# A change to a kernel

A Trainium2 kernel in raw Bass for eight cores. Each change is traced through the code before it is run; then its result is given, and at the end why.

## The inputs

From the reference program:

~~~python
kernel_name = 'mk_adaln_d1_jaxref_2048_691d61'
~~~

The reference program's inputs, by name, type and shape, before any split over the cores:

~~~text
L0_attn_x: float32 [4, 2048, 2048]
L0_attn_Wq: float32 [2048, 2048]
L0_attn_Wk: float32 [2048, 2048]
L0_attn_Wv: float32 [2048, 2048]
L0_attn_Wg: float32 [2048, 48]
L0_attn_Wo: float32 [2048, 2048]
L0_ffn_w_gating: float32 [2, 2048, 8192]
L0_ffn_w_linear: float32 [8192, 2048]
L0_c: float32 [4, 2048]
L0_wmod: float32 [2048, 12288]
~~~

## The kernel

This version passes the check below. Parts that the changes do not touch are left out, as marked.

~~~python
import numpy as np
import ml_dtypes
import concourse.bass as bass
import concourse.mybir as mybir
from concourse.bass_utils import run_bass_kernel_spmd
F32 = mybir.dt.float32
BF16 = mybir.dt.bfloat16
U8 = mybir.dt.uint8
ALU = mybir.AluOpType
AF = mybir.ActivationFunctionType
AX = mybir.AxisListType
BF = ml_dtypes.bfloat16
H, HD, D, NT, OT = 16, 128, 2048, 2048, 1024
NDC = 16
NHC = 64
KAPPA = float(HD) ** -0.5
INVIS = -2097152.0
THR_MIN = -1048576.0
CUR = 4194304.0
KEEP = 2.0 ** 127
EPS = 1e-5
def _cmp_row(b):
    return 32 * (b // 8) + 16 + b % 8
def _blocks(s):
    own = [2 * j + s for j in range(8)]
    oth = [2 * j for j in range(8)] if s == 1 else [15] + [2 * j - 1 for j in range(1, 8)]
    return own, oth
def _perm_ids(s):
    own, oth = _blocks(s)
    return np.concatenate([np.arange(b * 128, b * 128 + 128) for b in own + oth])
def _consts_for_parity(s):
# ... lines 32 to 37 left out
    c["cosk"] = np.tile(ck, (2, 1)).astype(BF)
# ... lines 39 to 56 left out
    Z = np.zeros((128, 128), np.float32)
# ... lines 58 to 62 left out
MOD_ORDER = [x for dc in range(16) for x in (16 + dc, dc)] + list(range(32, 96))
def _stage(ins):
    x = np.asarray(ins["L0_attn_x"], dtype=np.float32)
    def f32(n):
        return np.asarray(ins[n], np.float32)
# ... lines 68 to 107 left out
SLOTS = _slots()
NSL = len(SLOTS)
LAST_OF_G = {max(i for i, s in enumerate(SLOTS) if s[0] == g): g for g in range(2)}
BAND = {5 * g + k: [(jl, a, 8 * a + jl) for jl, a in b]
        for g in range(2) for k, b in enumerate([[(0, 0)], [(0, 1)], [(1, 0), (3, 0)],
                                                 [(1, 1), (3, 1)], [(2, 0), (2, 1)]])}
BSEQ = {p: k for k, p in enumerate(sorted(BAND))}
TRI_SEQ = {p: k for k, p in enumerate(p for p in sorted(BAND) if BAND[p][0][1] == 0)}
PV_AT = {4: [("W", 0), ("W", 1), ("W", 2), ("W", 3)], 5: [("W", 4), ("D", 0), ("D", 1)],
         6: [("D", 2), ("D", 3)], 7: [("D", 4)],
         9: [("W", 5), ("W", 6)], 10: [("W", 7), ("W", 8), ("W", 9)],
         11: [("D", 5), ("D", 6)], 12: [("D", 7), ("D", 8)], 13: [("D", 9), ("D", 10)],
         14: [("D", 11), ("D", 12)], 15: [("D", 13)], 16: [("D", 14)], 17: [("D", 15)],
         18: [("D", 16)], 19: [("D", 17)]}
G_END = {0: 7, 1: 19}
PV_FIRST = {3: [("W", 0), ("W", 1)], 4: [("W", 2), ("W", 3)], 5: [("W", 4)],
            7: [("D", 0), ("D", 1)], 8: [("D", 2), ("D", 3), ("D", 4)],
            10: [("W", 5), ("W", 6)], 11: [("W", 7), ("W", 8), ("W", 9)],
            12: [("D", 5), ("D", 6)], 13: [("D", 7), ("D", 8)], 14: [("D", 9), ("D", 10)],
            15: [("D", 11), ("D", 12)], 16: [("D", 13), ("D", 14)], 17: [("D", 15)],
            18: [("D", 16)], 19: [("D", 17)]}
G_END_FIRST = {0: 8, 1: 19}
MASK_AT = {}
for _p in range(NSL):
    MASK_AT.setdefault((2, 3, 4, 4, 5, 6, 7, 8)[_p] if _p < 8 else _p, []).append(_p)
MASK_FIRST = {5: [0], 6: [1, 2], 7: [3, 4], 8: [5, 6, 7, 8]}
MASK_FIRST.update({p: [p] for p in range(9, NSL)})
NP, NM = 8, 8
N_MM = {"Q": 16, "K": 16, "V": 64}
COST = {"Q": 1.0, "K": 1.0, "V": 0.26}
LATE_V = [("V", H - 1, 1), ("V", H - 1, 3)]
LATE_SLOTS = 5
def _long_tiles(h):
    n = h + 1
    if n == H:
        return LATE_V
    qk = [("Q", n, 0), ("Q", n, 1), ("K", n, 0), ("K", n, 1), ("K", n, 2), ("K", n, 3)]
    if n == H - 1:
        return qk + [("V", n, 0), ("V", n, 2)]
    return qk + [("V", n, 0), ("V", n, 1), ("V", n, 2), ("V", n, 3)]
def _small_at(h):
    n = h + 1
    at = {1 if h < H - 1 else LATE_SLOTS + 1: [("VC", h, 0)], 11: [("OT", h, 0)]}
    if h < 12:
        at[6 if h else 8] = [("MG", h, 0)]
        at[9 if h else 12] = [("MG", h, 1)]
    if h == 0:
        at[3] = [("T", 0, 0), ("T", 0, 1)]
    if h >= 1:
        at[5] = [("OT", h - 1, 1)]
    if n < H:
        at[14] = [("SC", n, 0)]
        at[17] = [("T", n, 0), ("T", n, 1)]
    return at
MG_OF = [("MG", c * 24 // 64 // 2, c * 24 // 64 % 2) for c in range(64)]
MG_BLOCKS = {t: [c for c in range(64) if MG_OF[c] == t] for t in MG_OF}
def _pace(h):
    tiles = _long_tiles(h)
    slow = 2 if h == H - 2 else 1
    costs = [COST[t[0]] * (slow if t[0] == "V" else 1) for t in tiles for _ in range(N_MM[t[0]])]
    ends = [int(x) for x in np.cumsum([N_MM[t[0]] for t in tiles])]
    total = sum(costs)
    nsl = NSL if h < H - 1 else LATE_SLOTS
    counts, done_at, i, acc = [], {}, 0, 0.0
    for p in range(NSL):
        n0 = i
        while i < len(costs) and (acc < total * (p + 1) / nsl - 1e-6 or p >= nsl - 1):
            acc += costs[i]
            i += 1
        counts.append(i - n0)
        done_at[p] = [t for t, en in zip(tiles, ends) if n0 < en <= i]
    return counts, done_at
PACE = [_pace(h) for h in range(H)]
SMALL = [_small_at(h) for h in range(H)]
def _tiles_at(h, p):
    small = SMALL[h].get(p, [])
    return ([t for t in small if t[0] == "T"] + PACE[h][1][p] +
            [t for t in small if t[0] != "T"])
START_TILES = [("Q", 0, 0), ("Q", 0, 1), ("K", 0, 0), ("K", 0, 1), ("K", 0, 2), ("K", 0, 3),
               ("V", 0, 0), ("V", 0, 1), ("GT", 0, 0), ("V", 0, 2), ("V", 0, 3),
               ("SC", 0, 0)]
PE_ORDER = list(START_TILES)
for _h in range(H):
    for _p in range(NSL):
        PE_ORDER.append(("S", _h, _p))
        PE_ORDER += _tiles_at(_h, _p)
PE_ORDER.append(("OT", H - 1, 1))
F_TILES = [t for t in PE_ORDER if t[0] != "S"]
F_NO = {t: i for i, t in enumerate(F_TILES)}
ACT_KINDS = ("Q", "K", "V", "VC", "OT", "T", "GT", "SC")
DVE_KINDS = ("MG", "SC")
ACT_NO, DVE_NO = {}, {}
for _t in F_TILES:
    if _t[0] in ACT_KINDS:
        ACT_NO[_t] = len(ACT_NO) + 1
    if _t[0] in DVE_KINDS:
        DVE_NO[_t] = len(DVE_NO) + 1
START_BANK = {("K", 0, 0): 0, ("K", 0, 1): 1, ("K", 0, 2): 2, ("K", 0, 3): 3,
              ("Q", 0, 0): 4, ("Q", 0, 1): 5}
F_BANK, F_BEFORE = {}, {}
_kf, _ks, _held = 0, 0, {}
for _t in PE_ORDER:
    if _t in START_BANK:
        F_BANK[_t] = START_BANK[_t]
    elif _t[0] in ("Q", "K", "V"):
        F_BANK[_t] = 6 + _kf % 2
        _kf += 1
    else:
        F_BANK[_t] = 4 + _ks % 2
        _ks += 1
    F_BEFORE[_t] = _held.get(F_BANK[_t])
    _held[F_BANK[_t]] = _t
def _rope_pos(h):
    return {7: [0], 10: [1], 13: [2]} if h < H - 1 else {}
WO_EARLY, WO_FROM = 6, 12
WO_COUNT = [0 if p < WO_FROM else WO_EARLY * 16 * (p - WO_FROM + 1) // (NSL - WO_FROM)
            - WO_EARLY * 16 * (p - WO_FROM) // (NSL - WO_FROM) for p in range(NSL)]
_cum = [sum(WO_COUNT[:p + 1]) for p in range(NSL)]
WO_DONE = {p: [u for u in range(WO_EARLY) if (_cum[p - 1] if p else 0) < 16 * (u + 1) <= _cum[p]]
           for p in range(NSL)}
_ot = F_BANK[("OT", H - 1, 1)]
WO_BANK = [6 + u % 2 if u < 8 else (9 - _ot, _ot, 6, 7)[u % 4] for u in range(32)]
WO_PRIOR = [max([v for v in range(u) if WO_BANK[v] == WO_BANK[u]], default=None) for u in range(32)]
STAT_AT = {}
_v = 0
for _u in range(8, 32):
    STAT_AT[_u] = []
    for _ in range(2):
        if _v <= _u - 2:
            STAT_AT[_u].append(_v)
            _v += 1
STAT_AT[32] = list(range(_v, 32))
UP_ORDER = [(hc, hf) for hf in range(2) for hc in range(4)] + \
           [(hc, hf) for hc in range(4, NHC) for hf in range(2)]
UP_NO = {u: k for k, u in enumerate(UP_ORDER)}
MOD_SLOT = [i % 8 for i in range(32)] + [(0, 1, 8, 9)[i % 4] for i in range(64)]
MOD_AFTER = {3: 0, 6: 1, 9: 2, 12: 3, 15: 4}
MOD_VAL, MOD_PRIOR = [], []
_cnt, _lastin = {}, {}
for _i, _s in enumerate(MOD_SLOT):
    _cnt[_s] = _cnt.get(_s, 0) + 16
    MOD_VAL.append(_cnt[_s])
    MOD_PRIOR.append(_lastin.get(_s))
    _lastin[_s] = _i
def build_nc():
    nc = bass.Bass("TRN2", target_bir_lowering=False)
    def din(name, shape, dt=F32):
        return nc.dram_tensor(name, list(shape), dt, kind="ExternalInput").ap()
    xtok = din("xtok", (NT, D))
    xoT = din("xoT", (128, NDC, OT))
    wqkv = din("wqkv", (H, 128, 3, NDC, 128))
    wo = din("wo", (NDC, 128, NDC, 128))
    wg = din("wg", (128, NDC, 48))
    wu = din("wu", (NHC, 128, 2, NDC, 128))
    wl = din("wl", (NDC, 128, NHC, 128))
    wmod = din("wmod", (96, 128, NDC, 128))
    cT = din("cT", (128, 16))
    cos_c = din("cosk", (128, NT), BF16)
    sin_c = din("sink", (128, NT), BF16)
    ident_c = din("ident", (128, 128), BF16)
    am_c = din("ameans", (128, 256), BF16)
    cmpadd_c = din("cmpadd", (128, 256), BF16)
# ... lines 270 to 272 left out
    outT = nc.dram_tensor("outT", [D, OT], F32, kind="ExternalOutput").ap()
    x2_dr = nc.dram_tensor("x2_dr", [128, NDC, OT], F32, kind="Internal").ap()
# ... lines 275 to 293 left out
    init_rdy = sem("init_rdy")
    f_full, f_evA, f_evV = sem("f_full"), sem("f_evA"), sem("f_evV")
    s_full, p_rdy, p_used = sem("s_full"), sem("p_rdy"), sem("p_used")
    pw_rdy, pw_used, tri_k = sem("pw_rdy"), sem("pw_used"), sem("tri_k")
# ... lines 298 to 300 left out
    pc_rdy, rank_k, tin_rdy = sem("pc_rdy"), sem("rank_k"), sem("tin_rdy")
    wo_ps, x2_rdy, x2b_rdy, sq_rdy, sq_free = (
        sem("wo_ps"), sem("x2_rdy"), sem("x2b_rdy"), sem("sq_rdy"), sem("sq_free"))
    mod2_k, mod2_rdy, var_k, var_rdy, ln2_a, rstd_rdy, mr_rdy = (
        sem("mod2_k"), sem("mod2_rdy"), sem("var_k"), sem("var_rdy"), sem("ln2_a"),
        sem("rstd_rdy"), sem("mr_rdy"))
    t1_k, t2_rdy, h2_rdy = sem("t1_k"), sem("t2_rdy"), sem("h2_rdy")
    up_ps, gel_rdy, act_rdy = sem("up_ps"), sem("gel_rdy"), sem("act_rdy")
    dn_ps, wl_used, res_rdy = sem("dn_ps"), sem("wl_used"), sem("res_rdy")
    AMAX = 210688
    arena = nc.alloc_sbuf_tensor("ARENA", [128, AMAX], U8)
    PS = nc.alloc_psum_tensor("PS", [128, 8, 512], F32)
    def V_(off, shape, dt):
        per = int(np.prod(shape[1:])) * mybir.dt.size(dt)
        assert off % 32 == 0 and off + per <= AMAX, (off, per)
        ap = arena[0:shape[0], off:off + per].bitcast(dt)
        if len(shape) > 2:
            names = [f"d{i}" for i in range(1, len(shape))]
            ap = ap.rearrange("p (" + " ".join(names) + ") -> p " + " ".join(names),
                              **{n: shape[i + 1] for i, n in enumerate(names)})
        return ap
    A, B, C, DD = 0, 65536, 131072, 163840
# ... lines 323 to 360 left out
    PW = V_(SC0 + 10496, [128, 4, 2, 128], BF16)
    SM = SC0 + 12800
# ... lines 363 to 375 left out
    XN_OFF = [B + 12288, B + 16384, B + 20480, B + 57472]
    xn = [V_(o, [128, D], BF16) for o in XN_OFF]
    WM_OFF = [DD + 16384 + 4096 * i for i in range(4)] + [B + 45184, B + 28672, B + 49280, B + 53376]
    WM_OFF += [C + 12288, C + 28672]
    wm_sb = [V_(o, [128, NDC, 128], BF16) for o in WM_OFF]
    WO_OFF = [DD + 16384, DD + 20480, A, A + 4096] + [A + 4096 * dc for dc in range(4, NDC)]
# ... lines 382 to 395 left out
    WL_OFF = [DD + 8192 * i for i in range(4)] + [C + 8192 * i for i in range(4)]
    wl_sb = [V_(o, [128, 32, 128], BF16) for o in WL_OFF]
    x2r = V_(SC0, [128, 2, OT], F32)
    def act_at(hc):
        return act_lo[:, hc, :] if hc < 32 else act_hi[:, hc - 32, :]
    def bank(b):
        return PS[:, b, :]
    OALL = PS[:, 0:4, :]
    NF = len(F_TILES)
    def sync_program(e):
        e.dma_start(out=csb, in_=cT).then_inc(c0_ld, 16)
        e.dma_start(out=ident, in_=ident_c).then_inc(c0_ld, 16)
        def load_x(t):
            if t >= 4:
                e.wait_ge(xn_rdy, t - 3)
            e.dma_start(out=x_sb[:, t % 4, :], in_=xtok[t * 128:(t + 1) * 128, :]
                        ).then_inc(x_ld[t % 4], 16)
# ... lines 413 to 418 left out
        def load_xo(dc):
            e.dma_start(out=x2[:, dc, :], in_=xoT[:, dc, :]).then_inc(xo_ld[dc], 16)
        def swap(p):
            h, i = p // 3, p % 3
            second = ("Q", h, 1) if i == 0 else ("K", h, 2 * i - 1)
            e.wait_ge(f_evA, ACT_NO[second])
            if p >= 2:
                e.wait_ge(rope_done, p - 1)
            e.dma_start(out=swp[0:64, p % 2, :], in_=raw[64:128, p % 2, :]
                        ).then_inc(sw_ld[p % 2], 16)
            e.dma_start(out=swp[64:128, p % 2, :], in_=raw[0:64, p % 2, :]
                        ).then_inc(sw_ld[p % 2], 16)
        for h in range(H):
            if h == H - 1:
                e.wait_ge(f_full, F_NO[("V", H - 2, 3)] + 1)
                for dc in range(3):
                    load_xo(dc)
            for i in range(3):
                swap(3 * h + i)
        e.wait_ge(f_full, F_NO[("V", H - 1, 3)] + 1)
        for dc in range(3, 6):
            load_xo(dc)
# ... lines 441 to 444 left out
        load_xo(8)
        e.wait_ge(f_full, NF)
        for dc in range(9, NDC):
            load_xo(dc)
        for u in range(32):
            hf, dc = u // 16, u % 16
            e.wait_ge(x2_rdy, u + 1)
            e.dma_start(out=x2_dr[:, dc, hf * 512:(hf + 1) * 512],
                        in_=x2[:, dc, hf * 512:(hf + 1) * 512]).then_inc(x2_st, 16)
        e.wait_ge(x2_st, 32 * 16)
        e.wait_ge(h2_rdy, 32)
        outv = outT.rearrange("(c p) t -> p c t", p=128)
        def load_x2r(dc):
            if dc >= 2:
                e.wait_ge(out_st[dc % 2], 16 * (dc // 2))
            e.dma_start(out=x2r[:, dc % 2, :], in_=x2_dr[:, dc, :]).then_inc(x2r_ld[dc % 2], 16)
        load_x2r(0)
        load_x2r(1)
        for dc in range(NDC):
            e.wait_ge(res_rdy, 2 * dc + 2)
            e.dma_start(out=outv[:, dc, :], in_=x2r[:, dc % 2, :]).then_inc(out_st[dc % 2], 16)
            if dc + 2 < NDC:
                load_x2r(dc + 2)
        e.wait_ge(out_st[0], 16 * 8)
        e.wait_ge(out_st[1], 16 * 8)
    def gpsimd_program(e):
        def load_mod(c):
            if c >= 36:
                e.wait_ge(f_full, F_NO[MG_OF[c - 36]] + 1)
            elif MOD_PRIOR[c] is not None:
                e.wait_ge(gm_done, MOD_PRIOR[c] + 1)
            e.dma_start(out=wm_sb[MOD_SLOT[c]], in_=wmod[c]).then_inc(wm_ld[MOD_SLOT[c]], 16)
        def load_qkv(h):
            for part in range(3):
                e.dma_start(out=wqkv_sb[:, h % 2, part], in_=wqkv[h, :, part]
                            ).then_inc(w_ld[h % 2][part], 16)
        for c in range(8):
            load_mod(c)
        load_qkv(0)
        e.dma_start(out=wg_sb, in_=wg).then_inc(wg_ld, 16)
        for c in range(8, 32):
            load_mod(c)
        e.wait_ge(xt_full, 64)
        e.wait_ge(rope_done, 2)
        load_qkv(1)
        for c in MG_BLOCKS[("MG", 0, 0)] + MG_BLOCKS[("MG", 0, 1)]:
            load_mod(32 + c)
        for h in range(H):
            if h + 2 < H:
                e.wait_ge(f_full, F_NO[("V", h, 3)] + 1)
                e.wait_ge(rope_done, 3 * h + 6)
                load_qkv(h + 2)
            for c in MG_BLOCKS.get(("MG", h + 1, 0), []) + MG_BLOCKS.get(("MG", h + 1, 1), []):
                load_mod(32 + c)
        def load_wo(dc):
            e.dma_start(out=wo_sb[dc], in_=wo[dc]).then_inc(wo_ld[dc], 16)
        e.wait_ge(f_full, F_NO[MG_OF[63]] + 1)
        for dc in range(2):
            load_wo(dc)
        e.wait_ge(f_full, F_NO[("V", H - 1, 3)] + 1)
        for dc in range(2, NDC):
            load_wo(dc)
        def load_up(hc):
            e.dma_start(out=wu_sb[:, hc % 4], in_=wu[hc]).then_inc(wu_ld[hc % 4], 16)
        e.wait_ge(rope_done, 3 * H)
        load_up(0)
        e.wait_ge(f_full, NF)
        load_up(1)
        e.wait_ge(wo_ps, 18)
        load_up(2)
        load_up(3)
        def load_down(u):
            dc, part = u // 2, u % 2
            e.dma_start(out=wl_sb[u % 8], in_=wl[dc, :, part * 32:(part + 1) * 32, :]
                        ).then_inc(wl_ld[u % 8], 16)
        for hc in range(4, NHC):
            e.wait_ge(up_ps, UP_NO[(hc - 4, 1)] + 1)
            load_up(hc)
        for u in range(4):
            e.wait_ge(up_ps, UP_NO[(60 + u, 1)] + 1)
            load_down(u)
        for u in range(4, 32):
            if u >= 8 and u % 2 == 0:
                e.wait_ge(wl_used, (u - 8) // 2 + 1)
            elif u >= 8:
                e.wait_ge(dn_ps, u - 7)
            load_down(u)
    def tensor_program(e):
        def bank_free(t):
            b = F_BEFORE[t]
            if b is not None and b[0] == "S":
                e.wait_ge(p_rdy, b[1] * NSL + b[2] + 1)
            if b in ACT_NO:
                e.wait_ge(f_evA, ACT_NO[b])
            if b in DVE_NO:
                e.wait_ge(f_evV, DVE_NO[b])
        def proj_tile(t):
            kind, n, i = t
            bank_free(t)
            part = 0 if kind == "Q" else 1
            e.wait_ge(w_ld[n % 2][part], 16 * (n // 2 + 1))
            for dc in range(NDC):
                mm = e.matmul(bank(F_BANK[t]), wqkv_sb[:, n % 2, part, dc, :],
                              hT[:, dc, i * 512:(i + 1) * 512],
                              start=(dc == 0), stop=(dc == NDC - 1))
                if dc == NDC - 1:
                    mm.then_inc(f_full, 1)
                yield mm
        def v_tile(t):
            _, n, i = t
            bank_free(t)
            e.wait_ge(w_ld[n % 2][2], 16 * (n // 2 + 1))
            for k in range(4):
                c = 4 * i + k
                for dc in range(NDC):
                    mm = e.matmul(bank(F_BANK[t])[:, k * 128:(k + 1) * 128],
                                  hT[:, dc, c * 128:(c + 1) * 128],
                                  wqkv_sb[:, n % 2, 2, dc, :],
                                  start=(dc == 0), stop=(dc == NDC - 1))
                    if k == 3 and dc == NDC - 1:
                        mm.then_inc(f_full, 1)
                    yield mm
        def vc_tile(t):
            h = t[1]
            bank_free(t)
            e.wait_ge(f_evA, ACT_NO[("V", h, 3)])
            for c in range(16):
                mm = e.matmul(bank(F_BANK[t])[:, 0:128], am[:, 118 - _cmp_row(2 * c):246 - _cmp_row(2 * c)],
                              V_sb[:, h % 2, c, 0:128], start=(c == 0), stop=(c == 15))
                if c == 15:
                    mm.then_inc(f_full, 1)
                yield mm
        def ot_tile(t):
            _, h, g = t
            bank_free(t)
            for jl in range(4):
                e.wait_ge(cmb, 8 * h + 4 * g + jl + 1)
                mm = e.matmul(bank(F_BANK[t])[:, jl * 128:(jl + 1) * 128],
                              o_sb[:, g, jl, :], ident, start=True, stop=True)
                if jl == 3:
                    mm.then_inc(f_full, 1)
                yield mm
        def sc_tile(t):
            n = t[1]
            bank_free(t)
            e.wait_ge(kc_rdy, 2 * n + 2)
            for j in range(8):
                yield e.matmul(bank(F_BANK[t])[:, j * 32:(j + 1) * 32],
                               Q_sb[:, n % 2, j * 128:(j + 1) * 128], kcmp[:, n % 2, :],
                               start=(j == 0), stop=False)
            yield e.matmul(bank(F_BANK[t])[:, 0:256], ident, cmpadd,
                           start=False, stop=True).then_inc(f_full, 1)
        def t_tile(t):
            _, n, i = t
            bank_free(t)
            e.wait_ge(tin_rdy, 3 * n + 3)
            for k in range(4):
                mm = e.matmul(bank(F_BANK[t])[:, k * 128:(k + 1) * 128],
                              Tin[:, 4 * i + k, :], ident, start=True, stop=True)
                if k == 3:
                    mm.then_inc(f_full, 1)
                yield mm
        def mg_tile(t):
            bank_free(t)
            blocks = MG_BLOCKS[t]
            for k, c in enumerate(blocks):
                e.wait_ge(wm_ld[MOD_SLOT[32 + c]], MOD_VAL[32 + c])
                for dc in range(NDC):
                    mm = e.matmul(bank(F_BANK[t])[:, k:k + 1], wm_sb[MOD_SLOT[32 + c]][:, dc, :],
                                  silu[:, dc:dc + 1], start=(dc == 0), stop=(dc == NDC - 1))
                    if k == len(blocks) - 1 and dc == NDC - 1:
                        mm.then_inc(f_full, 1)
                    yield mm
        def wo_tile(u):
# ... lines 619 to 632 left out
            for ec in range(NDC):
                mm = e.matmul(bank(WO_BANK[u]), wo_sb[dc][:, ec, :], oT[:, hf, ec, :],
                              start=(ec == 0), stop=(ec == NDC - 1))
                if ec == NDC - 1:
                    mm.then_inc(wo_ps, 1)
                yield mm
        TILE = {"Q": proj_tile, "K": proj_tile, "V": v_tile, "VC": vc_tile, "OT": ot_tile,
                "SC": sc_tile, "T": t_tile, "MG": mg_tile}
        def xt_tile(t):
            e.wait_ge(xn_rdy, t + 1)
            for i in range(4):
                b = 4 * t + i
                if b >= 6 and b % 2 == 0:
                    e.wait_ge(xt_evA, (b - 6) // 2 + 1)
                elif b >= 6:
# ... lines 648 to 654 left out
        def gemv(dc):
            if dc >= 2:
                e.wait_ge(mod_ev, 2 * (dc - 1))
            for a in range(2):
                c = 2 * dc + a
                e.wait_ge(wm_ld[MOD_SLOT[c]], MOD_VAL[c])
                for kc in range(NDC):
                    mm = e.matmul(bank(6 + dc % 2)[:, a:a + 1], wm_sb[MOD_SLOT[c]][:, kc, :],
                                  silu[:, kc:kc + 1], start=(kc == 0), stop=(kc == NDC - 1))
                mm.then_inc(gm_done, 1)
# ... lines 665 to 673 left out
        for dc in range(NDC):
# ... lines 675 to 680 left out
            for t in START_TILES[0:6]:
# ... lines 682 to 685 left out
                if dc == NDC - 1:
                    mm.then_inc(f_full, 1)
        e.wait_ge(mod_ev, 32)
        for t in START_TILES[6:]:
            if t[0] == "GT":
                bank_free(t)
                e.wait_ge(wg_ld, 16)
                for j in range(8):
                    for dc in range(NDC):
                        mm = e.matmul(bank(F_BANK[t])[:, j * 48:(j + 1) * 48],
                                      hT[:, dc, j * 128:(j + 1) * 128], wg_sb[:, dc, :],
                                      start=(dc == 0), stop=(dc == NDC - 1))
                mm.then_inc(f_full, 1)
            elif t[0] == "V":
                for _ in v_tile(t):
                    pass
            elif t[0] == "SC":
                e.wait_ge(c1_ld, 16 * 7)
                for _ in sc_tile(t):
                    pass
        def scores(h, p):
            g, segs = SLOTS[p]
            if p == 0:
                e.wait_ge(rope_done, 3 * h + 3)
            bank_free(("S", h, p))
            sb = bank(F_BANK[("S", h, p)])
            for n, (c, q0, wd, c0) in enumerate(segs):
                qs = slice(g * 512 + q0, g * 512 + q0 + wd)
                mm = e.matmul(sb[:, c0:c0 + wd], K_sb[:, h % 2, c * 128:(c + 1) * 128],
                              Q_sb[:, h % 2, qs], start=(n == 0), stop=(n == len(segs) - 1))
            mm.then_inc(s_full, 1)
        def pv_band(h, p):
# ... lines 718 to 720 left out
            if p == 0:
                e.wait_ge(f_evA, ACT_NO[("V", h, 3 if h < H - 1 else 2)])
                if h == 0:
                    e.wait_ge(init_rdy, 9)
            elif g == 1 and h == H - 1:
                e.wait_ge(f_evA, ACT_NO[("V", h, 3)])
            for jl, a, c in BAND[p]:
                if a == 0 and grp >= 1:
                    e.wait_ge(cmb, 4 * (grp - 1) + jl + 1)
                mm = e.matmul(bank(jl)[:, 129:258], PW[:, jl, a, :],
                              V_sb[:, h % 2, c + 4 * g, 0:129], start=(a == 0), stop=False)
            mm.then_inc(pw_used, 1)
        def pv(h, p):
# ... lines 734 to 736 left out
            P = P_sb[gs % NP]
# ... lines 738 to 749 left out
        def values(h, p):
            for kind, q in (PV_AT if h else PV_FIRST).get(p, ()):
                if kind == "W":
                    pv_band(h, q)
                else:
                    pv(h, q)
        def fillers(h):
            for t in _long_tiles(h):
                for mm in TILE[t[0]](t):
                    yield mm
            if h == H - 1:
                for u in range(WO_EARLY):
                    for mm in wo_tile(u):
                        yield mm
        for h in range(H):
            stream = fillers(h)
            for p in range(NSL):
                scores(h, p)
                if h >= 1:
                    values(h - 1, NSL + p)
                values(h, p)
                small = SMALL[h].get(p, ())
                for t in small:
                    if t[0] == "T":
                        for _ in t_tile(t):
                            pass
                for _ in range(PACE[h][0][p] + (WO_COUNT[p] if h == H - 1 else 0)):
                    next(stream)
                for t in small:
                    if t[0] != "T":
                        for _ in TILE[t[0]](t):
                            pass
            for _ in stream:
                pass
        for p in range(NSL, NSL + 2):
            values(H - 1, p)
        for u in range(WO_EARLY, 8):
            for _ in wo_tile(u):
                pass
        for _ in ot_tile(("OT", H - 1, 1)):
            pass
        def stats(u):
            hf, dc = u // 16, u % 16
            e.wait_ge(x2b_rdy, u + 1)
            e.matmul(bank(hf), ones, x2b[:, u % 2, :], start=(dc == 0), stop=(dc == 15))
            e.wait_ge(sq_rdy, u + 1)
            e.matmul(bank(2 + hf), ones, sqr[:, u % 2, :], start=(dc == 0), stop=(dc == 15)
                     ).then_inc(sq_free, 1)
        for u in range(8, 32):
            for _ in wo_tile(u):
                pass
            for v in STAT_AT[u]:
                stats(v)
        for v in STAT_AT[32]:
            stats(v)
        for k, (hc, hf) in enumerate(UP_ORDER):
            e.wait_ge(wu_ld[hc % 4], 16 * (hc // 4 + 1))
            if k == 0:
                e.wait_ge(x2_rdy, 32)
                e.wait_ge(h2_rdy, 16)
            if k == 2:
                e.wait_ge(var_rdy, 2)
            if k == 4:
                e.wait_ge(h2_rdy, 32)
            if k >= 4:
                e.wait_ge(act_rdy, k - 3)
            for proj in range(2):
                for dc in range(NDC):
                    mm = e.matmul(bank(2 * ((k + 2) % 4) + proj), wu_sb[:, hc % 4, proj, dc, :],
                                  h2[:, hf, dc, :], start=(dc == 0), stop=(dc == NDC - 1))
            mm.then_inc(up_ps, 1)
        for u in range(32):
            dc, part = u // 2, u % 2
            e.wait_ge(wl_ld[u % 8], 16 * (u // 8 + 1))
            if u == 0:
                e.wait_ge(act_rdy, 125)
            if u == 1:
                e.wait_ge(act_rdy, 128)
            for hf in range(2):
                if part == 0 and dc >= 4:
                    e.wait_ge(res_rdy, 2 * (dc - 4) + hf + 1)
                for hl in range(32):
                    mm = e.matmul(bank((2 * dc + hf + 4) % 8), wl_sb[u % 8][:, hl, :],
                                  act_at(part * 32 + hl)[:, hf * 512:(hf + 1) * 512],
                                  start=(part == 0 and hl == 0), stop=(part == 1 and hl == 31))
                if part == 1:
                    mm.then_inc(dn_ps, 1)
                elif hf == 1:
                    mm.then_inc(wl_used, 1)
    def scalar_program(e):
        e.wait_ge(c0_ld, 32)
        e.activation(silu1, csb, AF.Exp, scale=-1.0).then_inc(silu_e, 1)
        def xt_out(t):
            for i in (0, 2):
                b = 4 * t + i
                e.wait_ge(xt_full, b + 1)
                e.activation(hT[:, 4 * i:4 * i + 4, t * 128:(t + 1) * 128],
                             bank(b % 6).rearrange("p (c n) -> p c n", c=4), AF.Copy
                             ).then_inc(xt_evA, 1)
        e.wait_ge(init_rdy, 9)
        for t in range(NDC):
            e.wait_ge(st_rdy, t + 1)
            e.activation(rstd1[:, t:t + 1], mv[:, t, 1:2], AF.Ln, bias=epsv).then_inc(act_ln, 1)
            e.wait_ge(act_ln, t + 1)
            e.activation(rstd1[:, t:t + 1], rstd1[:, t:t + 1], AF.Exp, scale=-0.5
                         ).then_inc(rs_rdy, 1)
            e.wait_ge(nm_rdy, t + 1)
            if t >= 4:
                e.wait_ge(xt_full, 4 * (t - 3))
            e.activation(xn[t % 4], x_sb[:, t % 4, :], AF.Identity, bias=nmr[:, t:t + 1],
                         scale=rstd1[:, t:t + 1]).then_inc(xn_rdy, 1)
            if t >= 1:
                xt_out(t - 1)
        xt_out(15)
        def drain(t):
            kind, n, i = t
            src = bank(F_BANK[t])
            e.wait_ge(f_full, F_NO[t] + 1)
            if kind == "VC":
                e.activation(vcmp[:, n % 2, :], src[:, 0:128], AF.Copy).then_inc(f_evA, 1)
# ... lines 870 to 878 left out
            elif kind == "OT":
                e.activation(oT[:, i, n, :], src, AF.Copy).then_inc(f_evA, 1)
            elif kind == "SC":
                if n >= 1:
                    e.wait_ge(tin_rdy, 3 * n)
# ... lines 884 to 891 left out
        def cmp_out(h, g):
            grp = 2 * h + g
            e.wait_ge(o_done, 4 * grp + 4)
            if grp >= 1:
                e.wait_ge(cmb, 4 * grp)
            e.activation(t_sb, OALL[:, :, 258:386], AF.Copy).then_inc(cmp_rdy, 1)
        for t in START_TILES:
            if t[0] in ACT_KINDS:
                drain(t)
        for h in range(H):
            for p in range(NSL):
                gs = h * NSL + p
                e.wait_ge(s_full, gs + 1)
                if gs >= NP:
                    e.wait_ge(p_used, gs - NP + 1)
                e.activation(P_sb[gs % NP], bank(F_BANK[("S", h, p)]), AF.Exp, scale=KAPPA
                             ).then_inc(p_rdy, 1)
                if p == G_END[1] - NSL and h >= 1:
                    cmp_out(h - 1, 1)
                if p == (G_END if h else G_END_FIRST)[0]:
                    cmp_out(h, 0)
                for t in _tiles_at(h, p):
                    if t[0] in ACT_KINDS:
                        drain(t)
        cmp_out(H - 1, 1)
        drain(("OT", H - 1, 1))
        def apply2(k):
            hf, dc = k // 16, k % 16
            e.wait_ge(t2_rdy, k + 1)
            e.activation(h2[:, hf, dc, :], t2[:, k % 2, :], AF.Identity,
                         bias=modv[:, 48 + dc:49 + dc], scale=onepc[:, 16 + dc:17 + dc]
                         ).then_inc(h2_rdy, 1)
        def rstd2(hf):
            e.wait_ge(var_rdy, hf + 1)
            e.activation(varr, varr, AF.Ln, bias=epsv).then_inc(ln2_a, 1)
            e.wait_ge(ln2_a, hf + 1)
            e.activation(rstdr, varr, AF.Exp, scale=-0.5).then_inc(rstd_rdy, 1)
        e.wait_ge(mod2_rdy, 3)
        e.wait_ge(cmb, 8 * H)
        for u in range(32):
            hf, dc = u // 16, u % 16
            e.wait_ge(x2_rdy, u + 1)
            if u >= 2:
                e.wait_ge(sq_free, u - 1)
            e.activation(x2b[:, u % 2, :], x2[:, dc, hf * 512:(hf + 1) * 512], AF.Copy
                         ).then_inc(x2b_rdy, 1)
            e.activation(sqr[:, u % 2, :], x2[:, dc, hf * 512:(hf + 1) * 512], AF.Square
                         ).then_inc(sq_rdy, 1)
            if u == 18:
                rstd2(0)
            if 19 <= u < 27:
                apply2(2 * (u - 19))
                apply2(2 * (u - 19) + 1)
        rstd2(1)
        for k in range(16, 32):
            apply2(k)
        for k in range(128):
            e.wait_ge(up_ps, k + 1)
            if k >= 2:
                e.wait_ge(act_rdy, k - 1)
            e.activation(gel[:, k % 2, :], bank(2 * ((k + 2) % 4)), AF.Gelu_apprx_tanh
                         ).then_inc(gel_rdy, 1)
    def vector_program(e):
        e.memset(epsv, EPS).then_inc(init_rdy, 1)
        e.memset(ones, 1.0).then_inc(init_rdy, 1)
        e.memset(V_sb[:, :, :, 128:130], 1.0).then_inc(init_rdy, 1)
        e.memset(Tin, 0.0).then_inc(init_rdy, 1)
        e.memset(tsc, 1.0).then_inc(init_rdy, 1)
        e.wait_ge(init_rdy, 5)
        for q in range(4):
            e.memset(tsc[32 * q:32 * q + 16], KEEP).then_inc(init_rdy, 1)
        lnk = 0
        e.wait_ge(silu_e, 1)
        e.tensor_scalar(silu1, silu1, 1.0, None, ALU.add).then_inc(dve_ln, 1)
        e.wait_ge(dve_ln, 1)
        e.reciprocal(silu1, silu1).then_inc(dve_ln, 1)
        e.wait_ge(dve_ln, 2)
        e.tensor_tensor(silu, silu1, csb, ALU.mult).then_inc(silu_rdy, 1)
        lnk = 2
        def stats1(t):
            nonlocal lnk
            e.wait_ge(x_ld[t % 4], 16 * (t // 4 + 1))
            for q in range(4):
                e.bn_stats(out=bnst[:, t % 4, q, :], in_=x_sb[:, t % 4, q * 512:(q + 1) * 512]
                           ).then_inc(dve_ln, 1)
                lnk += 1
            e.wait_ge(dve_ln, lnk)
            e.bn_aggr(out=mv[:, t, :], in_=bnst[:, t % 4]).then_inc(st_rdy, 1)
        def xt_out(t):
            for i in (1, 3):
                b = 4 * t + i
                e.wait_ge(xt_full, b + 1)
                e.tensor_copy(hT[:, 4 * i:4 * i + 4, t * 128:(t + 1) * 128],
                              bank(b % 6).rearrange("p (c n) -> p c n", c=4)
                              ).then_inc(xt_evV, 1)
        def mod_evac(dc):
            e.wait_ge(gm_done, 2 * dc + 2)
            e.tensor_scalar(onepc[:, dc:dc + 1], bank(6 + dc % 2)[:, 0:1], 1.0, None, ALU.add
                            ).then_inc(mod_ev, 1)
            e.tensor_copy(modv[:, dc:dc + 1], bank(6 + dc % 2)[:, 1:2]).then_inc(mod_ev, 1)
        stats1(0)
        for t in range(NDC):
            e.wait_ge(rs_rdy, t + 1)
            e.scalar_tensor_tensor(nmr[:, t:t + 1], mv[:, t, 0:1], -1.0, rstd1[:, t:t + 1],
                                   ALU.mult, ALU.mult).then_inc(nm_rdy, 1)
            if t < 15:
                stats1(t + 1)
            if t >= 1:
                xt_out(t - 1)
                if t - 1 in MOD_AFTER:
# ... lines 1002 to 1006 left out
        for dc in range(NDC):
# ... lines 1008 to 1031 left out
        def top8(t):
# ... lines 1033 to 1046 left out
            if n >= 1:
                e.wait_ge(f_full, F_NO[("T", n - 1, 1)] + 1)
            T4 = Tin.rearrange("p j (q r) -> p j q r", q=4)
            for a in range(2):
# ... lines 1051 to 1065 left out
        def drain(t):
            kind, n, i = t
            e.wait_ge(f_full, F_NO[t] + 1)
            if kind == "MG":
                blocks = MG_BLOCKS[t]
                e.tensor_copy(modv[:, 32 + blocks[0]:33 + blocks[-1]],
                              bank(F_BANK[t])[:, 0:len(blocks)]).then_inc(f_evV, 1)
            elif kind == "SC":
                top8(t)
        ck = 0
        def combine(h, g):
# ... lines 1077 to 1083 left out
            if h >= 1:
                e.wait_ge(f_full, F_NO[("OT", h - 1, g)] + 1)
            for jl in range(4):
                e.scalar_tensor_tensor(t_sb[:, jl, :], bank(jl)[:, 0:128], cof[:, jl, 0:1],
# ... lines 1088 to 1100 left out
        e.wait_ge(gate_rdy, 1)
        drain(("SC", 0, 0))
        mk = 0
        def clamp(c0):
            nonlocal mk
            sl = modv[:, c0:c0 + 16]
            e.tensor_scalar(clsc[:, 0:16], sl, 0.0, 2.0, ALU.is_ge, ALU.mult).then_inc(mod2_k, 1)
            e.wait_ge(mod2_k, mk + 1)
            e.tensor_scalar(clsc[:, 16:32], clsc[:, 0:16], 1.0, None, ALU.subtract
                            ).then_inc(mod2_k, 1)
            e.wait_ge(mod2_k, mk + 2)
            e.tensor_tensor(clsc[:, 0:16], sl, clsc[:, 16:32], ALU.mult).then_inc(mod2_k, 1)
            e.wait_ge(mod2_k, mk + 3)
            e.tensor_scalar(clsc[:, 32:48], clsc[:, 0:16], 0.25, None, ALU.max
                            ).then_inc(mod2_k, 1)
            e.wait_ge(mod2_k, mk + 4)
            mk += 4
            e.tensor_tensor(sl, clsc[:, 16:32], clsc[:, 32:48], ALU.mult).then_inc(mod2_rdy, 1)
        def heads(P, p):
            k = p % 5
            if k < 2:
                return P[:, 0:128]
            return P.rearrange("p (s n) -> p s n", n=128)[:, 0:(3 if k == 4 else 4):(2 if k == 4 else 3), :]
        def twice(tab):
            return tab.unsqueeze(1).broadcast_to([128, 2, 128])
        def band(h, p):
            k, gs = p % 5, h * NSL + p
            P = P_sb[gs % NP]
# ... lines 1129 to 1142 left out
                e.tensor_tensor(heads(P, p), heads(P, p), twice(tri), ALU.min).then_inc(tri_k, 1)
            elif k == 3:
                e.tensor_tensor(PW[:, 1:4:2, 1, :], heads(P, p), twice(oth), ALU.min
                                ).then_inc(pw_rdy, 1)
            else:
                e.tensor_tensor(PW[:, 2, :, :], heads(P, p),
                                swam[:, 1, 0:256].rearrange("p (s n) -> p s n", s=2), ALU.min
                                ).then_inc(pw_rdy, 1)
                e.wait_ge(pw_rdy, nb + 1)
                e.tensor_tensor(P[:, 0:128], P[:, 0:128], tri, ALU.min).then_inc(tri_k, 1)
        m_count = 0
        m_of = {}
        def spread(h, p):
            nonlocal m_count
            g, segs = SLOTS[p]
            gs = h * NSL + p
            e.wait_ge(f_evA, ACT_NO[("T", h, g)])
            if gs >= NM:
                e.wait_ge(pm_rdy, gs - NM + 1)
            for (c, q0, wd, c0) in segs:
                q = g * 512 + q0
                e.stream_shuffle(M_32[:, gs % NM, c0 // 2:(c0 + wd) // 2],
                                 T_32[:, h % 2, q // 2:(q + wd) // 2], [c] * 32
                                 ).then_inc(m_rdy, 1)
                m_count += 1
            m_of[gs] = m_count
        def select(h, p):
            gs = h * NSL + p
            P = P_sb[gs % NP]
            e.wait_ge(m_rdy, m_of[gs])
            if p in TRI_SEQ:
                e.wait_ge(tri_k, 6 * h + TRI_SEQ[p] + 1)
            elif p in BAND:
                e.wait_ge(pw_rdy, 10 * h + BSEQ[p] + 1)
            else:
                e.wait_ge(p_rdy, gs + 1)
            e.tensor_tensor(P, P, M_sb[:, gs % NM, :], ALU.min).then_inc(pm_rdy, 1)
        def residual(u):
            hf, dc = u // 16, u % 16
            if hf == 0:
                e.wait_ge(xo_ld[dc], 16)
            e.wait_ge(wo_ps, u + 1)
            x2u = x2[:, dc, hf * 512:(hf + 1) * 512]
            e.scalar_tensor_tensor(x2u, bank(WO_BANK[u]), modv[:, 32 + dc:33 + dc], x2u,
                                   ALU.mult, ALU.add).then_inc(x2_rdy, 1)
        for h in range(H):
            ropes = _rope_pos(h)
            if h == H - 1:
                e.wait_ge(f_evV, DVE_NO[MG_OF[63]])
                clamp(32)
                clamp(80)
                e.tensor_scalar(onepc[:, 16:32], modv[:, 64:80], 1.0, None, ALU.add
                                ).then_inc(mod2_rdy, 1)
                e.wait_ge(mod2_rdy, 3)
            for p in range(NSL):
                gs = h * NSL + p
                if p in BAND:
                    band(h, p)
                at = MASK_AT if h else MASK_FIRST
                for q in at.get(p, ()):
                    select(h, q)
                for q in at.get(p + 1, ()):
                    spread(h, q)
                if p == G_END[1] - NSL and h >= 1:
                    combine(h - 1, 1)
                if p == (G_END if h else G_END_FIRST)[0]:
                    combine(h, 0)
                for t in _tiles_at(h, p):
                    if t[0] in DVE_KINDS:
                        drain(t)
                for i in ropes.get(p, ()):
                    rope(h + 1, i)
                if h == H - 1:
                    for u in WO_DONE[p]:
                        residual(u)
        combine(H - 1, 1)
        vk = 0
        def norm2(hf):
            nonlocal vk
            e.wait_ge(sq_free, 16 * hf + 16)
            if hf == 1:
                e.wait_ge(t2_rdy, 16)
            e.tensor_scalar(mrr, bank(hf), 1.0 / D, None, ALU.mult).then_inc(var_k, 1)
            e.wait_ge(var_k, vk + 1)
            e.tensor_tensor(rstdr, mrr, mrr, ALU.mult).then_inc(var_k, 1)
            e.wait_ge(var_k, vk + 2)
            vk += 2
            e.scalar_tensor_tensor(varr, bank(2 + hf), 1.0 / D, rstdr, ALU.mult, ALU.subtract
                                   ).then_inc(var_rdy, 1)
        def norm2b(hf):
            e.wait_ge(rstd_rdy, hf + 1)
            e.tensor_tensor(mrr, mrr, rstdr, ALU.mult).then_inc(mr_rdy, 1)
            e.wait_ge(mr_rdy, hf + 1)
        def apply2(k):
            hf, dc = k // 16, k % 16
            if k >= 2:
                e.wait_ge(h2_rdy, k - 1)
            e.tensor_tensor(t2[:, k % 2, :], x2[:, dc, hf * 512:(hf + 1) * 512], rstdr, ALU.mult
                            ).then_inc(t1_k, 1)
            e.wait_ge(t1_k, k + 1)
            e.tensor_tensor(t2[:, k % 2, :], t2[:, k % 2, :], mrr, ALU.subtract
                            ).then_inc(t2_rdy, 1)
        for u in range(WO_EARLY, 32):
            residual(u)
            if u == 17:
                e.wait_ge(x2_rdy, 16)
                norm2(0)
            if u == 18:
                norm2b(0)
            if 19 <= u < 27:
                apply2(2 * (u - 19))
                apply2(2 * (u - 19) + 1)
        e.wait_ge(x2_rdy, 32)
        norm2(1)
        norm2b(1)
        for k in range(16, 32):
            apply2(k)
        for k, (hc, hf) in enumerate(UP_ORDER):
            if hc == 32 and hf == 0:
                e.wait_ge(x2_st, 32 * 16)
            e.wait_ge(gel_rdy, k + 1)
            e.tensor_tensor(act_at(hc)[:, hf * 512:(hf + 1) * 512], gel[:, k % 2, :],
                            bank(2 * ((k + 2) % 4) + 1), ALU.mult).then_inc(act_rdy, 1)
        for dc in range(NDC):
            e.wait_ge(x2r_ld[dc % 2], 16 * (dc // 2 + 1))
            for hf in range(2):
                e.wait_ge(dn_ps, 2 * dc + hf + 1)
                e.scalar_tensor_tensor(x2r[:, dc % 2, hf * 512:(hf + 1) * 512],
                                       bank((2 * dc + hf + 4) % 8), modv[:, 80 + dc:81 + dc],
                                       x2r[:, dc % 2, hf * 512:(hf + 1) * 512],
                                       ALU.mult, ALU.add).then_inc(res_rdy, 1)
    with nc.Block() as blk:
        @blk.sync
        def _(eng):
            sync_program(eng)
        @blk.gpsimd
        def _(eng):
            gpsimd_program(eng)
        @blk.tensor
        def _(eng):
            tensor_program(eng)
        @blk.vector
        def _(eng):
            vector_program(eng)
        @blk.scalar
        def _(eng):
            scalar_program(eng)
    return nc
def kernel(**inputs):
    maps = _stage(inputs)
    nc = build_nc()
    res = run_bass_kernel_spmd(nc, maps, core_ids=list(range(8)))
    out = np.zeros((4, NT, D), np.float32)
    for core in range(8):
        b, s = core // 2, core % 2
        own = _perm_ids(s)[0:OT]
        oTv = np.asarray(res.results[core]["outT"])
        out[b, own] = oTv.T
    return out
~~~

## The check

Each version is built for the chip and then run in the instruction-level simulator with its race detector on. The run must end, and the outputs must be finite and agree with the reference within bounds. A version can fail by a data race, a semaphore race, a deadlock, NaN or inf, wrong values, a read of memory that it has not written, or a refusal by the build. The simulator fills memory that was never written with NaN and refuses most reads of bytes that still belong to an earlier tile. The race detector takes semaphore waits and drains, with what follows from them, as order. Queue order serves between TensorE's matmuls and transposes, except in the row-tile case below; on another engine it does not order a compute instruction's write after an earlier compute instruction's read, whatever the distance. It also counts as data races, when nothing orders them, two engines on one PSUM bank and 32-partition quadrant, reads included; two matmuls from different row tiles of one tiling mode into one bank and quadrant; and two Pool instructions in which different Q7 cores both read or both write the same 16 partitions, the cores being counted from each operand's start partition. A wait on an engine's compute instruction covers its earlier compute instructions. Most reads of SBUF or PSUM bytes last written under another tensor's name are refused, padding included.

## Change 1, to the kernel above

~~~diff
--- before.py
+++ after.py
@@ -156,7 +156,7 @@
     if h >= 1:
         at[5] = [("OT", h - 1, 1)]
     if n < H:
-        at[14] = [("SC", n, 0)]
+        at[14 if n < H - 1 else 15] = [("SC", n, 0)]
         at[17] = [("T", n, 0), ("T", n, 1)]
     return at
 MG_OF = [("MG", c * 24 // 64 // 2, c * 24 // 64 % 2) for c in range(64)]
@@ -219,6 +219,8 @@
     _held[F_BANK[_t]] = _t
 def _rope_pos(h):
     return {7: [0], 10: [1], 13: [2]} if h < H - 1 else {}
+CLAMP_STAGE = 12
+UP_EARLY = 20
 WO_EARLY, WO_FROM = 6, 12
 WO_COUNT = [0 if p < WO_FROM else WO_EARLY * 16 * (p - WO_FROM + 1) // (NSL - WO_FROM)
             - WO_EARLY * 16 * (p - WO_FROM) // (NSL - WO_FROM) for p in range(NSL)]
@@ -493,8 +495,11 @@
             if h + 2 < H:
                 e.wait_ge(f_full, F_NO[("V", h, 3)] + 1)
                 e.wait_ge(rope_done, 3 * h + 6)
+            for c in MG_BLOCKS.get(("MG", h + 1, 0), ()):
+                load_mod(32 + c)
+            if h + 2 < H:
                 load_qkv(h + 2)
-            for c in MG_BLOCKS.get(("MG", h + 1, 0), []) + MG_BLOCKS.get(("MG", h + 1, 1), []):
+            for c in MG_BLOCKS.get(("MG", h + 1, 1), ()):
                 load_mod(32 + c)
         def load_wo(dc):
             e.dma_start(out=wo_sb[dc], in_=wo[dc]).then_inc(wo_ld[dc], 16)
@@ -508,7 +513,7 @@
             e.dma_start(out=wu_sb[:, hc % 4], in_=wu[hc]).then_inc(wu_ld[hc % 4], 16)
         e.wait_ge(rope_done, 3 * H)
         load_up(0)
-        e.wait_ge(f_full, NF)
+        e.wait_ge(wo_ps, 14)
         load_up(1)
         e.wait_ge(wo_ps, 18)
         load_up(2)
@@ -809,12 +814,12 @@
                 e.wait_ge(h2_rdy, 16)
             if k == 2:
                 e.wait_ge(var_rdy, 2)
-            if k == 4:
-                e.wait_ge(h2_rdy, 32)
             if k >= 4:
                 e.wait_ge(act_rdy, k - 3)
             for proj in range(2):
                 for dc in range(NDC):
+                    if k == 4 and proj == 0:
+                        e.wait_ge(h2_rdy, 17 + dc)
                     mm = e.matmul(bank(2 * ((k + 2) % 4) + proj), wu_sb[:, hc % 4, proj, dc, :],
                                   h2[:, hf, dc, :], start=(dc == 0), stop=(dc == NDC - 1))
             mm.then_inc(up_ps, 1)
@@ -943,14 +948,18 @@
                 apply2(2 * (u - 19))
                 apply2(2 * (u - 19) + 1)
         rstd2(1)
-        for k in range(16, 32):
-            apply2(k)
-        for k in range(128):
+        def gelu(k):
             e.wait_ge(up_ps, k + 1)
             if k >= 2:
                 e.wait_ge(act_rdy, k - 1)
             e.activation(gel[:, k % 2, :], bank(2 * ((k + 2) % 4)), AF.Gelu_apprx_tanh
                          ).then_inc(gel_rdy, 1)
+        for k in range(16, 32):
+            apply2(k)
+            if k == UP_EARLY:
+                gelu(0)
+        for k in range(1, 128):
+            gelu(k)
     def vector_program(e):
         e.memset(epsv, EPS).then_inc(init_rdy, 1)
         e.memset(ones, 1.0).then_inc(init_rdy, 1)
@@ -1187,7 +1196,7 @@
                                    ALU.mult, ALU.add).then_inc(x2_rdy, 1)
         for h in range(H):
             ropes = _rope_pos(h)
-            if h == H - 1:
+            if h == CLAMP_STAGE:
                 e.wait_ge(f_evV, DVE_NO[MG_OF[63]])
                 clamp(32)
                 clamp(80)
@@ -1255,14 +1264,19 @@
         e.wait_ge(x2_rdy, 32)
         norm2(1)
         norm2b(1)
-        for k in range(16, 32):
-            apply2(k)
-        for k, (hc, hf) in enumerate(UP_ORDER):
+        def up_out(k):
+            hc, hf = UP_ORDER[k]
             if hc == 32 and hf == 0:
                 e.wait_ge(x2_st, 32 * 16)
             e.wait_ge(gel_rdy, k + 1)
             e.tensor_tensor(act_at(hc)[:, hf * 512:(hf + 1) * 512], gel[:, k % 2, :],
                             bank(2 * ((k + 2) % 4) + 1), ALU.mult).then_inc(act_rdy, 1)
+        for k in range(16, 32):
+            apply2(k)
+            if k == UP_EARLY + 2:
+                up_out(0)
+        for k in range(1, 128):
+            up_out(k)
         for dc in range(NDC):
             e.wait_ge(x2r_ld[dc % 2], 16 * (dc // 2 + 1))
             for hf in range(2):
~~~

### Trace

1. The diff, in order.
 - `_small_at`: the SC tile of n=15 moves from slot 14 to slot 15 of head 14 (banks 4/5, `f_full`, `f_evA`, `f_evV`).
 - New constants `CLAMP_STAGE = 12` and `UP_EARLY = 20`.
 - Pool queue: mod loads for MG(h+1,0) now precede `load_qkv(h+2)`.
 - `load_up(1)` waits `wo_ps` 14, not `f_full` NF.
 - TensorE k=4: `h2_rdy` 32 becomes 17+dc per matmul of proj 0.
 - ScalarE: `gelu(0)` runs after `apply2(20)`.
 - VectorE: clamps move from head 15 to head 12.
 - VectorE: `up_out(0)` runs after `apply2(22)`.

2. SC move. D entries of `PV_AT` reach 17, and with `at[17]` this gives NSL = 18. Head 14 has small keys 1, 5, 11, 15, 17, since MG needs h<12, so nothing is overwritten. All numbering and banks are derived from `PE_ORDER`. Before: S14, SC, S15, S16. After: S14, S15, SC, S16, S17. SC takes the bank after S15's, S16 takes the other, and S17 returns to SC's bank, waiting on both its `f_evA` and `f_evV` numbers because SC is in both kind lists. The total of small allocations is unchanged, so the parity of later tiles, `_ot` included, holds.

3. Can the later SC deadlock? TensorE's `sc_tile` waits `kc_rdy` 32, and the last rope of head 15 is issued on VectorE at p=13 of head 14. VectorE at p=15 does `select(15)`, `spread(16)`, then the SC drain. `select(15)` needs the exp of slot 15, which ScalarE issues before its own SC drain. `t_tile` at slot 17 waits `tin_rdy` 48, produced by `top8` at p=15, before any S17 result is needed. TensorE values ahead of it use D14 at slot 16 and D15 at slot 17, whose selects are at VectorE p=14 and p=15, both before the drain. No cycle appears. Interiors of `top8` and of the ScalarE SC drain are left out.

4. Pool order. The block split by `c*24//64` is 0-2, 3-5, 6-7, 8-10, 11-13, 14-15. `load_mod(32+c)` with c≥4 waits `f_full` of `MG_OF[c-4]`. For h=0: c=6,7 wait on blocks 2 and 3, tiles MG(0,0) and MG(0,1), at slots 8 and 12 of head 0. For h=1: c=11..13 wait on blocks 7, 8, 9, at latest MG(1,1), slot 9 of head 1. For h=10, the last with loads, the tile waited on is again at most MG(10,1). The Pool queue has already waited `rope_done` 3h+6, whose last rope is at p=13 of head h. So these waits are met by tiles of head h.

5. Does `load_qkv(h+2)` become circular? MG(h,1) needs its weights from iteration h-1, whose second loop waits at most on MG(h,0). Weights h+2 are first used by fillers of head h+1. Neither depends on the load that is delayed. Slots 0, 1, 8, 9 are still refilled only after the reading tile's `f_full`, and that tile had waited for the previous fill of the slot's semaphore, so no two fills share a count. Closed.

6. `load_up(1)`. Does `wo_ps` 14 cover what NF covered? TensorE order is early tiles 0-5, tiles 6 and 7, then `ot_tile(("OT", H - 1, 1))`, then wo tiles 8 onward. The fourteenth increment is tile 13, after that OT tile. The Trainium skill's tensor engine page states that matmuls start and complete in program order, so tile 13 done implies NF reached. It is the stronger wait. Tile 13 needs wo weights queued earlier on Pool and residuals, nothing from `load_up(1)`; `wo_ps` 18 follows. No deadlock.

7. k=4. `UP_ORDER[4]` is (0,1), so the matmul reads `h2[:, 1, dc, :]`, written by `apply2(16+dc)`, whose increment is number 17+dc. dc=0 waits 17, dc=7 waits 24, dc=15 waits 32. Proj 1 comes after 32 on the same queue; k=5,6,7 and later read either half under it. For k=0..3 all halves are 0, under `h2_rdy` 16. Closed exactly.

8. The interleaving. ScalarE: `apply2(16..20)`, `gelu(0)`, `apply2(21..31)`, `gelu(1)`. VectorE: `apply2(16..22)`, `up_out(0)`, `apply2(23..31)`, `up_out(1)`. VectorE `apply2(22)` waits `h2_rdy` 21, given by ScalarE `apply2(20)`, before the gelu. `gelu(0)` waits `up_ps` 1, needing TensorE k=0: `x2_rdy` 32, `h2_rdy` 16 and wu slot 0. None depends on hf=1 normalisation. `up_out(0)` waits `gel_rdy` 1. Then VectorE `apply2(23)` waits `h2_rdy` 22, from ScalarE `apply2(21)`, whose `t2_rdy` 22 is long met. At k=4 TensorE waits `act_rdy` 1, then 17 to 32, which both engines still deliver. With `UP_EARLY + 3` on VectorE the wait would have been `h2_rdy` 22 ahead of the multiply; 22 is the last safe place, and it is the one used. No cycle.

9. PSUM in that window. k=0 writes banks 4,5; k=1 6,7; k=2 0,1; k=3 2,3. `gelu(0)` reads bank 4 and `up_out(0)` bank 5 after `up_ps` 1, while TensorE is on other banks. `norm2(1)` reads banks 1 and 3 and k=2 waits `var_rdy` 2. k=4 returns to 4,5 after `act_rdy` 1, which follows both reads. Clean.

10. SBUF aliasing. Does `act_at(0)` overlap x2, still read by `apply2(23..31)`? Only hc=32 waits `x2_st`, so `act_lo` was already written without waiting for x2's stores and must be disjoint from x2. h2 likewise is read by TensorE while `act_lo` fills. Could `gel` share bytes with t2, mrr or rstdr, which the old order kept dead by then? The address lines are left out. x2r at SC0 takes 8192 bytes after `h2_rdy` 32 while gel is live, so gel lies outside that range; t2's own place is not shown. This stays the open risk.

11. Clamps at head 12. MG(11,1) is drained on VectorE at p=9 of head 11, and `f_evV` of it is waited. All of modv 32..95 is therefore written. Readers (`residual`, `apply2`, outputs) come in head 15 or after, and ScalarE still waits `mod2_rdy` 3. `onepc[16:32]` is distinct from columns 0-15. VectorE waits `mod2_rdy` 3 before going on, so `clsc` is dead again before rope and `top8` work of head 12. No MG drain follows to overwrite modv.

12. Weighing. No count or order in the printed lines breaks. The riskiest new access is `gelu(0)` writing `gel` among the `apply2` steps; its placement rests on unseen offsets. The forecast is a pass, with that aliasing as the remaining doubt.

Verdict before the run: it passes the check (chance of passing: 80 in 100).

### Result

The version passed the check.

## Why change 1 passed

A near version deadlocked:

~~~text
DeadlockException: Deadlock detected!
simulate(): machine quiescent with 5 timeline(s) still parked — deadlock:
  Core 0: PE waits for PL, PL waits for PE.
  Core 0: PE is stuck at I-3014 (EventSemaphore, just before kernel.py:550): w_ld0_0 (Sem117) is 16 and must be >= 32. PL I-513 (DMACopy, kernel.py:481) would add 16, but comes 2 instructions after I-511, where PL is stuck; 6 more instructions would add to it.
  Core 0: PL is stuck at I-511 (EventSemaphore, just before kernel.py:478): f_full (Sem191) is 31 and must be >= 38. PE I-3042 (Matmult, kernel.py:550) would add 1, but comes 28 instructions after I-3014, where PE is stuck; 249 more instructions would add to it.
[cut]
~~~

From that version to this one:

~~~diff
--- before.py
+++ after.py
@@ -496,8 +496,10 @@
                 e.wait_ge(f_full, F_NO[("V", h, 3)] + 1)
                 e.wait_ge(rope_done, 3 * h + 6)
-            for c in MG_BLOCKS.get(("MG", h + 1, 0), []) + MG_BLOCKS.get(("MG", h + 1, 1), []):
+            for c in MG_BLOCKS.get(("MG", h + 1, 0), ()):
                 load_mod(32 + c)
             if h + 2 < H:
                 load_qkv(h + 2)
+            for c in MG_BLOCKS.get(("MG", h + 1, 1), ()):
+                load_mod(32 + c)
         def load_wo(dc):
             e.dma_start(out=wo_sb[dc], in_=wo[dc]).then_inc(wo_ld[dc], 16)
~~~

The place where this change could most easily have broken is the Pool queue. It now loads part of the next head's MG weights ahead of `load_qkv(h + 2)`. Each `load_mod` for block c waits on the tile of block c-4.

For h=0, MG(1,0) holds blocks 6 and 7. These wait on blocks 2 and 3, tiles MG(0,0) and MG(0,1), which belong to head 0 and need no head-2 weights. MG(1,1) holds blocks 8, 9 and 10. Block 10 waits on block 6, which is tile MG(1,0) at slot 6 of head 1.

In the near version that wait stood before `load_qkv(2)`. Twelve start tiles and nineteen tiles of head 0 make 31, the value at which the message finds `f_full`. By the code's pacing MG(1,0) is the seventh tile of head 1, so its count is 38, the value Pool waited for. Head 1's first filler, Q of head 2, needs `w_ld0_0` at 32. I-513 would add to it, two instructions behind Pool's wait at I-511, so each engine waits for the other.

The line that keeps this right is the second loop, `for c in MG_BLOCKS.get(("MG", h + 1, 1), ()):`, placed after `load_qkv(h + 2)`. The deciding rule is in the code: the Pool program runs its waits in order. The message confirms the cycle.

On a chip. No chip run of this version is shown, and a pass in the simulator leaves that open.

The trace in hindsight. The forecast was right. Steps 4 and 5 decided it: the first loop's waits are met by head h, and the second loop, which may wait on the next head's MG(h+1,0), comes after `load_qkv(h + 2)` has been issued. Step 5's "Neither depends on the load that is delayed" is false as worded for the fillers of head h+1, which do need `load_qkv(h + 2)`; no cycle follows, because the loads moved ahead of it wait only on tiles of head h or earlier.

Step 8 is false in "22 is the last safe place". `gelu(0)` waits only for `up_ps` 1, and ScalarE then goes on to `apply2(21)`, which supplies `h2_rdy` 22. `up_out(0)` after `apply2(23)`, or even after `apply2(31)`, would therefore close no cycle (not run).

Step 10 rested on left-out offsets, and steps 3 and 6 partly on left-out interiors. The pass settles, for the simulator, the doubt about `gel` sharing bytes with live norm buffers.

To carry over. When weight loads are moved ahead of other loads on one in-order DMA queue, work out which tile each moved load's wait names, and check that this tile can finish without the load now queued behind it.
